# A change to a kernel

A Trainium2 kernel in raw Bass. Each change is traced through the code before it is run; then its result is given, and at the end why.

## The inputs

The reference program's inputs, by name, type and shape:

~~~text
x: float32 [4, 512, 512]
ctx_1024: float32 [4, 512, 256]
g_xattn: float32 [4]
g_ffn: float32 [4]
L0_xattn_in_proj_w: float32 [512, 256]
L0_xattn_conv_w: float32 [512, 1, 4]
L0_xattn_conv_b: float32 [512]
L0_xattn_x_proj_w: float32 [48, 512]
L0_xattn_dt_proj_w: float32 [512, 16]
L0_xattn_dt_proj_b: float32 [512]
L0_xattn_A_log: float32 [512, 16]
L0_xattn_D: float32 [512]
L0_ffn_w_gate: float32 [512, 2048]
L0_ffn_w_up: float32 [512, 2048]
L0_ffn_w_down: float32 [2048, 512]
L1_xattn_Wq: float32 [128, 256]
L1_xattn_bq: float32 [128]
L1_xattn_Wk: float32 [128, 256]
L1_xattn_bk: float32 [128]
L1_ffn_gate_w: float32 [1408, 512]
L1_ffn_up_w: float32 [1408, 512]
L1_ffn_down_w: float32 [512, 1408]
L1_ffn_gate_s: float32 [1408]
L1_ffn_up_s: float32 [1408]
L1_ffn_down_s: float32 [512]
L2_xattn_in_proj_w: float32 [512, 256]
L2_xattn_conv_w: float32 [512, 4]
L2_xattn_conv_b: float32 [512]
L2_xattn_x_proj_w: float32 [48, 512]
L2_xattn_dt_proj_w: float32 [512, 16]
L2_xattn_dt_proj_b: float32 [512]
L2_xattn_A_log: float32 [512, 16]
L2_xattn_D: float32 [512]
L2_ffn_gate_w: float32 [512, 1536]
L2_ffn_up_w: float32 [512, 1536]
L2_ffn_down_w: float32 [1536, 512]
L2_ffn_gate_scale: float32 [1536]
L2_ffn_up_scale: float32 [1536]
L2_ffn_down_scale: float32 [512]
L3_xattn_Wq: float32 [512, 2048]
L3_xattn_Wk: float32 [256, 2048]
L3_xattn_Wv: float32 [256, 2048]
L3_xattn_Wo: float32 [2048, 512]
L3_xattn_gq: float32 [128]
L3_xattn_gk: float32 [128]
L3_ffn_w1: float32 [2048, 512]
L3_ffn_b1: float32 [2048]
L3_ffn_gamma: float32 [2048]
L3_ffn_beta: float32 [2048]
L3_ffn_w2: float32 [512, 2048]
L3_ffn_b2: float32 [512]
~~~

## The kernel

This version passes the check below. Parts that the changes do not touch are left out, as marked.

~~~python
from contextlib import ExitStack
import numpy as np
import concourse.bass as bass
from concourse import mybir
P = 128
B, S, D = 4, 512, 512
CD = 256
NT = S // P
NK = D // P
CK = CD // P
EPS = 1e-5
F32 = mybir.dt.float32
# ... lines 13 to 16 left out
AX = mybir.AxisListType
DI, DS, DC, DR = 512, 16, 4, 16
XP = DR + 2 * DS
NE = DI // P
# ... lines 21 to 24 left out
H, HD = 16, 128
HEAD_COLS = NK * HD + CK * 2 * HD
F3 = 2048
# ... lines 28 to 30 left out
BIT_W = 23600 - NK * F3 // 2
RND = 1.5 * 2.0**23
# ... lines 33 to 50 left out
NROWS = 8 + 3 * D + 3 * F3
def flamingo(nc, x_d, ctx_d, small_d, rows_d, min_d, mdt_d, ffn_d, qk_d, head_d, wo_d, bit_d, out_d, stages=STAGES):
    with ExitStack() as stack:
# ... lines 54 to 57 left out
        xres = sb("xres", B * NT * D)
        ln = sb("ln", NT * D)
        lnT = sb("lnT", NK * S)
        ctx = sb("ctx", CK * S)
        ident = sb("ident", P)
        small = sb("small", NSMALL)
        gates = sb("gates", 16)
        stat = sb("stat", 160)
        idle = sb("idle", 1)
        ones = sb("ones", P)
        down_rows = sb("down_rows", 2 * D)
# ... lines 69 to 72 left out
        arena = room[:, 0:arena_cols]
        ring = room[:, arena_cols:]
        stash = nc.dram_tensor("stash", (3 * B * P, NE * S), F32, kind="Internal").ap()
        scratch = nc.dram_tensor("bc_scratch", (2 * B * 2 * DS, S), F32, kind="Internal").ap()
        ps = stack.enter_context(nc.psum_tensor("ps", [P, 8, 512], F32))
        def split(buf, *pieces):
            at, out = 0, []
            for n in pieces:
                out.append(buf[:, at:at + n])
                at += n
            assert at <= buf.shape[1], (at, buf.shape)
            return out
        def t3(ap, a):
            return ap.rearrange("p (a n) -> p a n", a=a)
# ... lines 87 to 92 left out
        GU, DN = 8 * D, 4 * D
# ... lines 94 to 99 left out
        (m_h, m_z, m_delta, m_du, m_dA0, m_dA1, m_dBu, m_hC0, m_hC1, m_bc0, m_bc1, m_xd, m_pad, m_diag) = split(
            arena[:, :], *[NE * S] * 9, 2 * S, 2 * S, S, NE * (S + DC - 1), NE * P)
        m_u, m_nd, m_e, m_w, m_u2, m_nd2 = split(ring, *[NE * S] * 6)
# ... lines 103 to 105 left out
        (g_y0, g_y1, g_z0, g_z1) = split(arena[:, :], *[NE * S] * 4)
        g_y, g_z = (g_y0, g_y1), (g_z0, g_z1)
        (f_sg0, f_sg1, f_raw, f_abs, f_cmp, f_sum, f_hT0, f_hT1, s_delta, s_du, s_y, s_dA, s_h, s_B, s_C) = split(
            arena[:, :], S, S, 4 * S, 4 * S, 3 * S, 2 * S, 4 * S, 4 * S, *[NE * S] * 5, S, S)
        f_bit, (f_tmp, f_ds) = arena[:, 2 * S:2 * S + BIT_CHUNK], split(arena[:, 10 * S:15 * S], 4 * D, D)
        f_sg, f_hT = (f_sg0, f_sg1), (f_hT0, f_hT1)
        rows_sb = {1: down_rows[:, 0:D], 2: down_rows[:, D:2 * D]}
        SLOT2 = GROUPS[2][0] * TILE_COLS
        (e_w, e_lnT, e_sg0, e_sg1, e_h, e_hT0, e_hT1, e_ds, e_out) = split(
            arena[:, :], TILES[2] * TILE_COLS // 2, 3 * NK * S // 2, S, S, 3 * S, 9 * S // 2, 9 * S // 2, D, D)
        e_w, e_lnT, e_hT0, e_hT1 = (v.bitcast(BF16) for v in (e_w, e_lnT, e_hT0, e_hT1))
        e_sg, e_hT = (e_sg0, e_sg1), (e_hT0, e_hT1)
        e_raw = [ring[:, i * SLOT2:(i + 1) * SLOT2] for i in range(2)]
        e_tmp = ring[:, 2 * SLOT2:]
        (a_w, a_q, a_k, a_P, a_PT) = split(arena[:, :], 2 * CK * P, S, S, 4 * S, 4 * S)
        (h_out, h_w0, h_w1, h_kv0, h_kv1, h_kT0, h_kT1, h_q, h_sq, h_ksq, h_P, h_PT, h_bit0, h_bit1) = split(
            arena[:, 0:BIT_W], H * S, HEAD_COLS, HEAD_COLS, NT * 256, NT * 256, S, S, S, S, NT * HD, 4 * S, 4 * S,
            BIT_PIECE, BIT_PIECE)
        h_bit = (h_bit0, h_bit1)
        h_w, h_kv, h_kT = (h_w0, h_w1), (h_kv0, h_kv1), (h_kT0, h_kT1)
# ... lines 126 to 133 stand in the diff
        def psb(bank, n=1):
            return ps[:, bank:bank + n, :].rearrange("p a n -> p (a n)").bitcast(BF16)
        small_loaded, rows_loaded, x_loaded = sem("small_loaded"), sem("rows_loaded"), sem("x_loaded")
        consts_ready, gates_ready, ident_ready = sem("consts_ready"), sem("gates_ready"), sem("ident_ready")
        x_done = sem("x_done")
        out_stored = sem("out_stored")
        ln_ready = sem("ln_ready")
        tr_done, lnT_ready = sem("tr_done"), sem("lnT_ready")
# ... lines 142 to 171 left out
        h_wo_loaded, h_qss_used = sem("h_wo_loaded"), sem("h_qss_used")
        h_kvp, h_kv_raw, h_ksum, h_kn, h_ktr, h_kT_ready = (
            sem("h_kvp"), sem("h_kv_raw"), sem("h_ksum"), sem("h_kn"), sem("h_ktr"), sem("h_kT_ready"))
        h_qp, h_q_ready, h_qss, h_s, h_max, h_exp, h_P_ready = (
            sem("h_qp"), sem("h_q_ready"), sem("h_qss"), sem("h_s"), sem("h_max"), sem("h_exp"), sem("h_P_ready"))
        h_tr, h_PT_ready, h_pv, h_out_ready, h_proj = (
            sem("h_tr"), sem("h_PT_ready"), sem("h_pv"), sem("h_out_ready"), sem("h_proj"))
        b_b1_loaded, b_rloaded, b_abs_loaded, b_wabs, b_sum = (
            sem("b_b1_loaded"), sem("b_rloaded"), sem("b_abs_loaded"), sem("b_wabs"), sem("b_sum"))
        b_wloaded, b_wq_ready = [sem("b_wloaded0"), sem("b_wloaded1")], sem("b_wq_ready")
        b_xq_ready, b_xtr, b_xT_ready, b_mm1, b_gelu = (
            sem("b_xq_ready"), sem("b_xtr"), sem("b_xT_ready"), sem("b_mm1"), sem("b_gelu"))
# ... lines 184 to 191 left out
        def x_tile(b, t):
            return xres[:, bass.ds(b * (NT * D) + t * D, D)]
# ... lines 194 to 216 left out
        class Chain:
            def __init__(self, eng, sem):
                self.eng, self.sem, self.start, self.k, self.it, self.n = eng, sem, 0, 0, 0, 0
            def link(self, ins):
                ins.then_inc(self.sem, 1)
                self.k += 1
                self.eng.wait_ge(self.sem, self.it * self.n + (self.start + self.k))
# ... lines 224 to 231 left out
            def batches_peeled(self, n, n_last, body):
                self.start += self.k
                def counted(b, last):
                    self.it, self.n, self.k = b, n, 0
                    body(b, last)
                    assert self.k == (n_last if last else n), ("links of the body", last, self.k)
                batches(self.eng, counted)
                self.start, self.k, self.it = self.start + (B - 1) * n + n_last, 0, 0
        block = stack.enter_context(nc.Block())
        @block.sync
        def _(sp):
# ... lines 243 to 248 left out
            sp.dma_start(down_rows[:, :], rows_d[:, 8:8 + 2 * D].partition_broadcast(P)).then_inc(rows_loaded, 16)
            for b in range(B):
                sp.dma_start(t3(xres[:, b * NT * D:(b + 1) * NT * D], NT),
                             x_d[b * S:(b + 1) * S, :].rearrange("(t p) d -> p t d", p=P)).then_inc(x_loaded, 16)
# ... lines 253 to 283 left out
            def gate_mamba(stage):
                sp.wait_ge(x_done, B * stage)
# ... lines 286 to 292 left out
            def ffn(stage, s):
                def body(b):
                    at = 0
                    for g, n in enumerate(GROUPS[s]):
                        if g >= 2:
                            sp.wait_ge(up_done, b * TILES[s] + (TILE_BASE[s] + sum(GROUPS[s][:g - 1])))
                        elif not isinstance(b, int):
                            sp.wait_ge(up_done, b * TILES[s] + (TILE_BASE[s] - sum(GROUPS[s][g + 3:])))
                        elif s:
                            sp.wait_ge(up_done, TILE_BASE[s] - sum(GROUPS[s - 1][g + 3:]))
                        sp.dma_start(ring_gu[g % 2][:, 0:n * 2 * NK * P], ffn_d[s][:, at:at + n * 2 * D]
# ... lines 304 to 308 left out
                        sp.dma_start(ring_dn[g % 2][:, 0:n * D], ffn_d[s][:, at + n * 2 * D:at + n * TILE_COLS]
                                     ).then_inc(dn_loaded[g % 2], 16)
                        at += n * TILE_COLS
                    if s == 1:
                        if not isinstance(b, int):
# ... lines 314 to 323 left out
            def attention1(stage):
                sp.wait_ge(x_done, B * stage)
# ... lines 326 to 329 left out
            def attention3(stage):
                sp.wait_ge(x_done, B * stage)
                sp.dma_start(wo3, wo_d.rearrange("(h p) n -> p h n", p=P)).then_inc(h_wo_loaded, 16)
                load_ctx(0, a_qk, 2 * B)
                def body(b, last):
                    for h in range(H):
                        sp.wait_ge(h_qp, b * H + max(h - 1, 0))
                        sp.dma_start(h_w[h % 2], head_d[h * P:(h + 1) * P, :]).then_inc(h_wloaded[h % 2], 16)
                        if h >= 2:
                            sp.wait_ge(b_wq_ready, b * H + (h - 1))
                        else:
                            sp.wait_ge(b_wq_ready, b * H)
                        sp.dma_start(h_bit[h % 2], bit_d[:, bass.ds(b * BIT_CHUNK + h * BIT_PIECE, BIT_PIECE)]
                                     ).then_inc(b_wloaded[h % 2], 16)
                    if not last:
# ... lines 345 to 351 stand in the diff
                    sp.dma_start(buf, rows_d[:, at:at + n].partition_broadcast(P)).then_inc(arrived, 16)
            plan = [lambda: mamba(0), lambda: ffn(1, 0), lambda: attention1(2), lambda: ffn(3, 1),
                    lambda: gate_mamba(4), lambda: ffn8(5), lambda: attention3(6), lambda: bitnet(7)]
            for run in plan[:stages]:
                run()
            for b in range(B):
                if stages == 8:
                    sp.wait_ge(b_done, NT * (b + 1))
                else:
                    sp.wait_ge(x_done, B * (stages - 1) + b + 1)
                sp.dma_start(out_d[b * S:(b + 1) * S, :].rearrange("(t p) d -> p t d", p=P),
                             t3(xres[:, b * NT * D:(b + 1) * NT * D], NT)).then_inc(out_stored, 16)
            sp.wait_ge(out_stored, 16 * B)
        @block.gpsimd
        def _(pool):
            nc.gpsimd.memset(ident[:, :], 0.0).then_inc(ident_ready, 1)
            pool.wait_ge(ident_ready, 1)
            nc.gpsimd.affine_select(out=ident[:, :], in_=ident[:, :], compare_op=ALU.not_equal, fill=1.0, base=0,
# ... lines 370 to 372 left out
            nc.gpsimd.tensor_copy(identb_, ident[:, :]).then_inc(ident_ready, 1)
            nc.gpsimd.memset(idle[:, :], 0.0).then_inc(ident_ready, 1)
            pool.wait_ge(ident_ready, 5)
            def wait(sem, value, count):
                pool.wait_ge(sem, value)
                pool.wait_ge(zeros_added, count)
                nc.gpsimd.tensor_tensor(idle[:, :], idle[:, :], idle[:, :], ALU.add).then_inc(zeros_added, 1)
            def feed_states(stage, s):
                pool.wait_ge(x_done, B * stage)
# ... lines 382 to 404 left out
            if stages > 1:
                feed_states(1, 0)
            if stages > 3:
                feed_states(3, 1)
            if stages > 1:
                pool.wait_ge(s_y_stored, B * 16 * (2 if stages > 3 else 1))
        @block.scalar
        def _(act):
            chain = Chain(act, act_chain)
# ... lines 414 to 516 left out
            def ffn(stage, s):
                T = TILES[s]
                act.wait_ge(x_done, B * stage)
# ... lines 520 to 538 left out
            def ffn8(stage):
                T, base = TILES[2], TILE_BASE[2]
                act.wait_ge(x_done, B * stage)
# ... lines 542 to 552 left out
            def attention1(stage):
                act.wait_ge(x_done, B * stage)
                P3, PT3 = t3(a_P, NT), t3(a_PT, NT)
                neg, total = stat[:, 64:68], stat[:, 68:72]
                def body(b, last):
                    act.wait_ge(x_done, b + B * stage)
# ... lines 559 to 573 left out
            def attention3(stage):
                P3, PT3 = t3(h_P, NT), t3(h_PT, NT)
                rs, nb, total, gqk = stat[:, 100:104], stat[:, 104:108], stat[:, 108:112], stat[:, 112:113]
                def take_kv(b, h):
                    hh = b * H + h
                    act.wait_ge(h_kvp, hh + 1)
                    act.wait_ge(h_pv, b * H + max(h - 1, 0))
# ... lines 581 to 594 left out
                def body(b, last):
                    for h in range(H):
                        for t in range(NT):
                            act.wait_ge(h_max, (b * H + h) * NT + (t + 1))
                            nc.scalar.activation(P3[:, t, :], ps[:, 4 + t, :], ACT.Exp, bias=nb[:, t:t + 1],
                                                 scale=rs[:, t:t + 1], accum_out=total[:, t:t + 1]).then_inc(h_exp, 1)
# ... lines 601 to 608 left out
                        act.wait_ge(h_pv, b * H + (h + 1))
                        nc.scalar.activation(h_out3[:, h, :], ps[:, 0, :], ACT.Copy).then_inc(h_out_ready, 1)
                    if not last:
                        start(b + 1)
                act.wait_ge(x_done, B * stage)
                start(0)
                batches(act, body)
            def bitnet(stage):
                dq1, sc2, rnd = stat[:, 116:120], stat[:, 132:134], stat[:, 134:135]
                def take_xqT(u):
                    act.wait_ge(b_xtr, u + 1)
                    act.wait_ge(b_mm1, u)
                    nc.scalar.activation(b_xqT, psb(4)[:, 0:D], ACT.Copy).then_inc(b_xT_ready, 1)
                def take_hqT(u):
                    act.wait_ge(b_htr, u + 1)
                    act.wait_ge(b_mm2, u)
                    nc.scalar.activation(b_hqT, psb(5, 2), ACT.Copy).then_inc(b_hT_ready, 1)
# ... lines 626 to 629 left out
                def step(batch, j, first=False, left=B * NT):
                    u = batch * NT + j
                    if left > 1:
                        act.wait_ge(b_mm1, u + 2)
                        if not first:
                            act.wait_ge(b_hq_ready, u)
                        jn = (j + 1) % NT
                        nc.scalar.activation(b_ga[jn % 2], ps[:, 0:4, :], ACT.Gelu, scale=dq1[:, jn:jn + 1]
                                             ).then_inc(b_gelu, 1)
                    if not first:
                        take_hqT(u - 1)
                    scale_up(u, j)
                    if left > 2:
                        take_xqT(u + 2)
                act.wait_ge(x_done, B * stage)
# ... lines 645 to 647 left out
                nc.scalar.activation(b_ga[0], ps[:, 0:4, :], ACT.Gelu, scale=dq1[:, 0:1]).then_inc(b_gelu, 1)
# ... lines 649 to 655 left out
        def _(pe):
# ... lines 657 to 667 left out
            def mamba(stage):
                y3, diag3 = t3(m_dBu, NE), t3(m_diag, NE)
# ... lines 670 to 684 left out
                def body(b, last):
# ... lines 686 to 688 left out
                    for n in range(DS):
                        if n == 0:
                            pe.wait_ge(x_done, b + B * stage)
# ... lines 692 to 715 left out
            def gate_mamba(stage):
                for b in range(B):
                    y3 = t3(g_y[b % 2], NE)
                    pe.wait_ge(g_y_ready, b + 1)
                    if b < 2:
                        pe.wait_ge(x_done, B * stage)
                    else:
                        pe.wait_ge(x_done, B * stage + b - 1)
# ... lines 724 to 727 left out
            def ffn(stage, s):
                T = TILES[s]
                pe.wait_ge(x_done, B * stage)
                transpose_ln(stage, 0)
                def body(b, last):
                    first = [0]
# ... lines 734 to 749 left out
                    def down(g):
# ... lines 751 to 756 left out
                        else:
                            pe.wait_ge(h_ready, b * T + (TILE_BASE[s] + first[g + 1]))
                        if g == 0:
                            pe.wait_ge(x_done, b + B * stage)
# ... lines 761 to 779 left out
            def ffn8(stage):
# ... lines 781 to 783 left out
                pe.wait_ge(x_done, B * stage)
                transpose_ln(stage, 0)
                def body(b, first, last):
                    def gate_up(g):
# ... lines 788 to 790 left out
                        for j in range(n):
                            t = g * n + j
                            for u, (signal, left) in enumerate(((gate_done, sg_ready), (up_done, h_ready))):
                                if t >= 2:
                                    pe.wait_ge(left, b * T + (base + t - 1))
# ... lines 796 to 798 left out
                    def down(g):
# ... lines 800 to 802 left out
                        if g == 0:
                            pe.wait_ge(x_done, b + B * stage)
# ... lines 805 to 828 left out
            def attention1(stage):
# ... lines 830 to 832 left out
                def body(b, last):
                    pe.wait_ge(x_done, b + B * stage)
# ... lines 835 to 853 left out
            def attention3(stage):
                P3, PT3 = t3(h_P, NT), t3(h_PT, NT)
                pe.wait_ge(h_wo_loaded, 16)
                def body(b, last):
# ... lines 858 to 861 left out
                    def keys_values(b, h):
                        _, wkv = weights(h)
                        pe.wait_ge(h_wloaded[h % 2], b * (H // 2 * 16) + (h // 2 + 1) * 16)
                        pe.wait_ge(h_out_ready, b * H + max(h - 1, 0))
                        pe.wait_ge(h_qss_used, b * H + h)
# ... lines 867 to 873 left out
                    def keys_transposed(b, h):
                        pe.wait_ge(h_kn, b * H + (h + 1))
# ... lines 876 to 899 left out
                    for h in range(H):
                        pe.wait_ge(h_kT_ready, b * H + (h + 1))
                        if h == 0:
                            pe.wait_ge(x_done, b + B * stage)
# ... lines 904 to 908 left out
                        for k in range(NT):
                            for t in range(NT):
                                if k == 0:
                                    pe.wait_ge(h_P_ready, (b * H + h) * NT + (t + 1))
                                mm = nc.tensor.transpose(ps[:, 4 + k, t * P:(t + 1) * P], P3[:, t, k * P:(k + 1) * P], ident[:, :])
# ... lines 914 to 917 left out
                        for k in range(NT):
# ... lines 919 to 921 left out
                            mm = nc.tensor.matmul(ps[:, 0, :], kv[:, k, HD:2 * HD], PT3[:, k, :], start=(k == 0), stop=(k == NT - 1))
                        mm.then_inc(h_pv, 1)
                    if not last:
                        start(b + 1)
                    pe.wait_ge(h_out_ready, (b + 1) * H)
# ... lines 927 to 933 left out
                pe.wait_ge(x_done, B * stage)
                pe.wait_ge(b_wabs, B)
                product(ps[:, 0, 0:B], [(ones[:, :], stat[:, 120:120 + B])]).then_inc(b_sum, 1)
# ... lines 937 to 939 left out
            def bitnet(stage):
                w1, w2 = t3(b_w1, NK), t3(b_w2, NF)
                xT, hT = t3(b_xqT, NK), t3(b_hqT, NF)
                xq3, diag3 = t3(b_xq, NT), t3(b_diag, NT)
                def transpose_x(j):
                    for k in range(NK):
                        mm = nc.tensor.transpose(psb(4)[:, k * P:(k + 1) * P], xq3[:, j, k * P:(k + 1) * P], identb_)
                    mm.then_inc(b_xtr, 1)
                def hidden(u, j):
                    pe.wait_ge(b_xT_ready, u + 1)
                    for f in range(4):
                        cols = slice(f * 512, (f + 1) * 512)
                        mm = product(ps[:, f, :], [(xT[:, k, :], w1[:, k, cols]) for k in range(NK)]
                                     + [(diag3[:, j, :], b_b1[:, cols])])
                    mm.then_inc(b_mm1, 1)
                def out(u):
                    pe.wait_ge(b_hq_ready, u + 1)
                    for f in range(NF):
                        mm = nc.tensor.transpose(psb(5, 2)[:, f * P:(f + 1) * P], b_hq[:, f * P:(f + 1) * P], identb_)
# ... lines 959 to 962 left out
                def step(batch, j, first=False, left=B * NT):
                    u = batch * NT + j
                    if not first:
                        out(u - 1)
                    if left > 2:
                        jn = (j + 2) % NT
                        if jn == 0:
                            pe.wait_ge(b_xq_ready, batch + 2)
# ... lines 971 to 976 stand in the diff
                    if u:
                        pe.wait_ge(b_xT_ready, 1)
                    transpose_x(u)
                    if u:
                        pe.wait_ge(b_gelu, 1)
                    hidden(u, u)
                bit_steps(pe, step)
                out(B * NT - 1)
            plan = [lambda: mamba(0), lambda: ffn(1, 0), lambda: attention1(2), lambda: ffn(3, 1),
                    lambda: gate_mamba(4), lambda: ffn8(5), lambda: attention3(6), lambda: bitnet(7)]
            for run in plan[:stages]:
                run()
        @block.vector
        def _(dve):
            v = nc.vector
            chain = Chain(dve, dve_chain)
            link = chain.link
# ... lines 994 to 996 left out
            v.memset(stat[:, 134:135], RND)
            gqk = v.tensor_tensor(stat[:, 112:113], const("gq"), const("gk"), ALU.mult)
            gqk.then_inc(consts_ready, 1)
            dve.wait_ge(ident_ready, 5)
            def rsqrt(out, a, n, tmp):
                half, sq = tmp[:, 0:n], tmp[:, n:2 * n]
                v.tensor_scalar(half, a, -0.5, None, ALU.mult)
                link(v.tensor_scalar(out.bitcast(I32), a.bitcast(I32), 1, None, ALU.logical_shift_right))
                link(v.tensor_scalar(out.bitcast(I32), out.bitcast(I32), -1.0, float(0x5F3759DF), ALU.mult, ALU.add))
                for _ in range(3):
                    link(v.tensor_tensor(sq, out, out, ALU.mult))
                    link(v.tensor_tensor(sq, sq, half, ALU.mult))
                    link(v.scalar_tensor_tensor(out=out, in0=sq, scalar=1.5, in1=out, op0=ALU.add, op1=ALU.mult))
            def layernorm(stage, b):
                st, mv, var, rs, tmp = stat[:, 0:24], stat[:, 24:32], stat[:, 32:36], stat[:, 36:40], stat[:, 40:48]
                for t in range(NT):
                    last = v.bn_stats(st[:, 6 * t:6 * t + 6], x_tile(b, t))
                link(last)
                v.memset(stat[:, 159:160], 0.0)
                for t in range(NT):
                    last = v.bn_aggr(mv[:, 2 * t:2 * t + 2], st[:, 6 * t:6 * t + 6])
                link(last)
                link(v.tensor_scalar(var, mv.rearrange("p (t c) -> p t c", c=2)[:, :, 1], EPS, None, ALU.add))
                rsqrt(rs, var, NT, tmp)
# ... lines 1021 to 1024 left out
                for t in range(NT):
                    last = v.tensor_scalar(ln3[:, t, :], x_tile(b, t), mv[:, 2 * t:2 * t + 1], rs[:, t:t + 1],
                                           ALU.subtract, ALU.mult)
                last.then_inc(ln_ready, 1)
            LN_LINKS = 3 + 11
            def add_x(stage, b, t, product):
                return v.scalar_tensor_tensor(out=x_tile(b, t), in0=product, scalar=tg(stage), in1=x_tile(b, t),
                                              op0=ALU.mult, op1=ALU.add)
            def state_step(s, b, i):
                j, k = divmod(i, 4)
                h3, y3 = t3(s_h, NE), t3(s_y, NE)
                Bn, Cn = (v_.unsqueeze(1).broadcast_to([P, NE, S]) for v_ in (s_B, s_C))
# ... lines 1037 to 1043 left out
                elif k == 1:
                    dve.wait_ge(s_dA_ready, before + 1)
                    dve.wait_ge(s_dBu_ready, before + 1)
                    v.tensor_tensor_scan(s_h, s_dA, s_h, 0.0, ALU.mult, ALU.add).then_inc(s_scan_done, 1)
                elif k == 2:
# ... lines 1049 to 1051 left out
                else:
# ... lines 1053 to 1055 left out
                    v.tensor_tensor(s_y, s_y, s_h, ALU.add).then_inc(s_y_added, 1)
            def mamba(stage):
# ... lines 1058 to 1072 left out
                def softplus(f, m):
# ... lines 1074 to 1082 left out
                    v.tensor_tensor(nd, nd, m_e, ALU.subtract).then_inc(sp_corrected, 1)
                def take_next(f, b):
                    dve.wait_ge(sp_ln, f + 1)
                    dve.wait_ge(sp_corrected, f + 1)
                    v.tensor_tensor(m_delta, m_nd, m_w, ALU.add).then_inc(delta_ready, 1)
                def body(b, last):
                    front_b, front_a = 2 * b + 1, 2 * b + 2
                    for n in range(DS):
# ... lines 1091 to 1095 left out
                        v.tensor_tensor_scan(m_h, m_dA[n % 2], m_dBu, 0.0, ALU.mult, ALU.add).then_inc(scan_done, 1)
# ... lines 1097 to 1129 left out
                    ins.then_inc(x_done, 1)
# ... lines 1131 to 1141 left out
                front = 3 + 1
                n = DS + front + 1 + LN_LINKS
                chain.batches_peeled(n + front + 1, n, body)
            def gate_mamba(stage):
                layernorm(stage, 0)
                for b in range(B):
# ... lines 1148 to 1155 left out
                    ins.then_inc(x_done, 1)
# ... lines 1157 to 1184 left out
            def ffn(stage, s):
                T = TILES[s]
                dve.wait_ge(x_done, B * stage)
# ... lines 1188 to 1192 left out
                def body(b, last):
# ... lines 1194 to 1225 left out
                    for t in range(NT):
# ... lines 1227 to 1229 left out
                        else:
                            tmp = t3(f_tmp, NT)[:, t, :]
                            link(v.tensor_tensor(tmp, ps[:, t, :], f_ds, ALU.mult))
                            ins = v.tensor_tensor(x_tile(b, t), x_tile(b, t), tmp, ALU.add)
                    ins.then_inc(x_done, 1)
                return body
            def run_ffn(stage, s):
# ... lines 1237 to 1239 left out
                dve.wait_ge(x_done, B * (stage + 1))
            def ffn8(stage):
# ... lines 1242 to 1254 left out
                def body(b, first, last):
                    for g in range(4):
                        for j in range(n):
                            t = g * n + j
                            if j == 0 and not (first and g == 0):
# ... lines 1260 to 1265 left out
                            if first and g < 3:
# ... lines 1267 to 1277 left out
                    for t in range(NT):
                        dve.wait_ge(ffn_done, (b + B * 2) * NT + (t + 1))
                        link(v.tensor_tensor(e_out, ps[:, t, :], e_ds, ALU.mult))
                        ins = v.tensor_tensor(x_tile(b, t), x_tile(b, t), e_out, ALU.add)
                        if t < NT - 1:
                            link(ins)
                    ins.then_inc(x_done, 1)
                dve.wait_ge(x_done, B * stage)
# ... lines 1286 to 1292 left out
                links = 4 * 3 + LN_LINKS + 3 + 2 * NT - 1
                chain.start, chain.k = chain.start + chain.k, 0
                with dve.Fori(1, B - 1) as b:
                    chain.start, chain.it, chain.n = chain.start - links, b, links
                    body(b, False, False)
                    assert chain.k == links, chain.k
                chain.start, chain.k, chain.it = chain.start + (B - 1) * links, 0, 0
                body(B - 1, False, True)
                dve.wait_ge(x_done, B * (stage + 1))
            def attention1(stage):
                P3 = t3(a_P, NT)
                neg, total, inv = stat[:, 64:68], stat[:, 68:72], stat[:, 72:76]
                def body(b, last):
                    dve.wait_ge(x_done, b + B * stage)
                    layernorm(stage, b)
                    dve.wait_ge(a_e, b + 1)
                    v.tensor_reduce(neg, ps[:, 4:8, :], AX.X, ALU.max, negate=True).then_inc(a_max, 1)
                    dve.wait_ge(a_exp, b + 1)
                    link(v.reciprocal(inv, total))
                    for t in range(NT):
                        ins = v.tensor_scalar(P3[:, t, :], P3[:, t, :], inv[:, t:t + 1], None, ALU.mult)
                    ins.then_inc(a_P_ready, 1)
                    for t in range(NT):
                        dve.wait_ge(a_x, b * NT + (t + 1))
# ... lines 1317 to 1339 stand in the diff
                    link(v.tensor_copy(bit_sum, ps[:, 0, 0:B]))
                    for i in range(B):
                        pair = i // 2 * 2
                        ins = v.tensor_tensor(bit_mean[:, i:i + 1], bit_sum[:, pair:pair + 1], bit_sum[:, pair + 1:pair + 2], ALU.add)
                    link(ins)
                    link(v.tensor_scalar(bit_mean, bit_mean, 1.0 / (F3 * D), EPS, ALU.mult, ALU.max))
                    v.reciprocal(bit_inv, bit_mean).then_inc(b_sum, 1)
                def round_bit(b, h):
                    w = h_bit[h % 2]
                    dve.wait_ge(b_wloaded[h % 2], b * (H // 2 * 16) + (h // 2 + 1) * 16)
                    link(v.tensor_scalar(w, w, bit_inv[:, bass.ds(b, 1)], RND, ALU.mult, ALU.add))
                    link(v.tensor_scalar(w, w, RND, 1.0, ALU.subtract, ALU.min))
                    v.tensor_scalar(b_w[:, bass.ds(b * BIT_CHUNK + h * BIT_PIECE, BIT_PIECE)], w, -1.0, None, ALU.max
                                    ).then_inc(b_wq_ready, 1)
                def body(b, last):
                    for h in range(H):
                        for t in range(NT):
                            dve.wait_ge(h_s, (b * H + h) * NT + (t + 1))
                            link(v.tensor_reduce(mx[:, t:t + 1], ps[:, 4 + t, :], AX.X, ALU.max, negate=True))
                            v.tensor_tensor(nb[:, t:t + 1], mx[:, t:t + 1], rs[:, t:t + 1], ALU.mult).then_inc(h_max, 1)
                        for t in range(NT):
                            dve.wait_ge(h_exp, (b * H + h) * NT + (t + 1))
                            link(v.reciprocal(inv[:, t:t + 1], total[:, t:t + 1]))
# ... lines 1363 to 1372 stand in the diff
                    ins.then_inc(x_done, 1)
                dve.wait_ge(x_done, B * stage)
# ... lines 1375 to 1420 stand in the diff
                    dve.wait_ge(b_gelu, u + 1)
                    for i in range(4):
                        ins = v.bn_stats(st[:, 6 * i:6 * i + 6], ga[:, i * 512:(i + 1) * 512])
                    link(ins)
                    v.memset(stat[:, 159:160], 0.0)
                    link(v.bn_aggr(mv, st))
                    link(v.tensor_scalar(stat[:, 75:76], mv[:, 1:2], EPS, None, ALU.add))
                    link(v.scalar_tensor_tensor(out=ga, in0=ga, scalar=mv[:, 0:1], in1=b_gamma, op0=ALU.subtract, op1=ALU.mult))
                    rsqrt(rs, stat[:, 75:76], 1, tmp)
                    link(v.scalar_tensor_tensor(out=ga, in0=ga, scalar=rs, in1=b_beta, op0=ALU.mult, op1=ALU.add))
                    mx = stat[:, 78:79]
                    link(v.tensor_reduce(mx, ga, AX.X, ALU.max, apply_absolute_value=True))
                    row_scales(mx, sc2[:, j % 2:j % 2 + 1], dq2[:, j % 2:j % 2 + 1], bit_mean[:, 2:3]
                               ).then_inc(b_scale_ready, 1)
                NORMALIZE = 3 + 1 + 11 + 2 + 2
                def clip(u, j):
                    ga = b_ga[j % 2]
                    dve.wait_ge(b_round, u + 1)
                    dve.wait_ge(b_htr, u)
                    link(v.tensor_scalar(b_hq, ga, RND - 128.0, RND, ALU.max, ALU.subtract))
                    v.tensor_scalar(b_hq, b_hq, 127.0, None, ALU.min).then_inc(b_hq_ready, 1)
                def final(u, j):
                    dve.wait_ge(b_mm2, u + 1)
                    link(v.scalar_tensor_tensor(out=b_tmp, in0=ps[:, 7, :], scalar=dq2[:, j % 2:j % 2 + 1], in1=b_b2,
                                                op0=ALU.mult, op1=ALU.add))
# ... lines 1446 to 1465 stand in the diff
                    chain.start -= n
                    for j in range(NT):
                        step(c, j)
                    assert chain.k == start + n, chain.k - start
                chain.start, chain.k, chain.it = chain.start + n + start + (B - 2) * n, 0, 0
# ... lines 1471 to 1476 stand in the diff
            for run in plan[:stages]:
                run()
def tiles(a, n):
    return a.reshape(n, P, -1).transpose(1, 0, 2).reshape(P, -1)
def pack(x):
    c = np.ascontiguousarray
    small = []
    for layer in ("L0", "L2"):
        w = {k: x[f"{layer}_xattn_{k}"] for k in ("conv_w", "conv_b", "dt_proj_b", "A_log", "D")}
        small += [tiles(w["conv_w"].reshape(DI, DC), NE), tiles(w["conv_b"], NE), tiles(w["dt_proj_b"], NE),
                  tiles(w["A_log"], NE), tiles(w["D"], NE)]
# ... lines 1488 to 1504 left out
    return {
        "x": x["x"].reshape(B * S, D),
        "ctx": c(x["ctx_1024"].reshape(B, S, CK, P).transpose(0, 3, 2, 1).reshape(B * P, CK * S)),
# ... lines 1508 to 1515 left out
        "head": c(np.concatenate([
            x["L3_xattn_Wq"].reshape(NK, P, H, HD).transpose(2, 1, 0, 3).reshape(H, P, -1),
            np.stack([x["L3_xattn_Wk"].reshape(CK, P, H, HD), x["L3_xattn_Wv"].reshape(CK, P, H, HD)], 3)
# ... lines 1519 to 1522 left out
def kernel(**inputs):
# ... lines 1524 to 1529 left out
    out = nc.dram_tensor("out", (B * S, D), F32, kind="ExternalOutput").ap()
# ... lines 1531 to 1533 left out
    return r.results[0]["out"].reshape(B, S, D)
~~~

## The check

Each version is built for the chip and then run in the instruction-level simulator with its race detector on. The run must end, and the outputs must be finite and agree with the reference within bounds. A version can fail by a data race, a semaphore race, a deadlock, NaN or inf, wrong values, a read of memory that it has not written, or a refusal by the build. The simulator fills memory that was never written with NaN and refuses most reads of bytes that still belong to an earlier tile.

## Change 1, to the kernel above

~~~diff
--- before.py
+++ after.py
@@ -126,8 +126,9 @@
         h_out3 = t3(h_out, H)
         wo3 = t3(ring[:, 2 * SLOT - H * D:], H)
         b_w = room[:, BIT_W:BIT_W + NK * F3].bitcast(BF16)
-        (b_b1, b_gamma, b_beta, b_b2, b_ga0, b_ga1, b_hq, b_hqT, b_nx, b_xq, b_xqT, b_diag, b_tmp) = split(
-            arena[:, 0:BIT_W], F3, F3, F3, D, F3, F3, F3 // 2, F3 // 2, NT * D, NT * D // 2, D // 2, NT * P, D)
+        (b_ga0, b_ga1, b_hq, b_hqT, b_tmp) = split(arena[:, 0:H * S], F3, F3, F3 // 2, F3 // 2, D)
+        (b_b1, b_gamma, b_beta, b_b2, b_nx, b_xq, b_xqT, b_diag) = split(
+            arena[:, H * S:BIT_W], F3, F3, F3, D, NT * D, NT * D // 2, D // 2, NT * P)
         b_ga = (b_ga0, b_ga1)
         b_w1, b_w2 = b_w[:, 0:NK * F3], b_w[:, NK * F3:]
         b_xq, b_xqT, b_hq, b_hqT = (v.bitcast(BF16) for v in (b_xq, b_xqT, b_hq, b_hqT))
@@ -345,7 +346,7 @@
                         load_ctx(b + 1, h_kvp, b * H + H)
                 batches(sp, body)
             def bitnet(stage):
-                sp.wait_ge(x_done, B * stage)
+                sp.wait_ge(h_out_ready, B * H)
                 for buf, name, arrived in ((b_b1, "b1", b_b1_loaded), (b_gamma, "gamma", b_rloaded),
                                            (b_beta, "beta", b_rloaded), (b_b2, "b2", b_rloaded)):
                     at, n = ROWS[name]
@@ -971,6 +972,7 @@
                         transpose_x(jn)
                         pe.wait_ge(b_gelu, u + 2)
                         hidden(u + 2, jn)
+                pe.wait_ge(x_done, B * stage)
                 pe.wait_ge(b_xq_ready, 1)
                 pe.wait_ge(b_b1_loaded, 16)
                 for u in range(2):
@@ -1317,23 +1319,63 @@
                         ins = add_x(stage, b, t, ps[:, 4 + t, :])
                     ins.then_inc(x_done, 1)
                 chain.batches(LN_LINKS + 1, body)
+            dq1, dq2, sc2 = stat[:, 116:120], stat[:, 130:132], stat[:, 132:134]
+            bit_mean = stat[:, 124:128]
+            nx3, xq3, diag3 = t3(b_nx, NT), t3(b_xq, NT), t3(b_diag, NT)
+            def row_scales(mx, sc, dequant, weight_mean):
+                link(v.tensor_scalar(mx, mx, EPS, None, ALU.max))
+                link(v.reciprocal(sc, mx))
+                v.tensor_scalar(sc, sc, 127.0, None, ALU.mult)
+                return v.tensor_scalar(dequant, mx, weight_mean, 1.0 / 127.0, ALU.mult, ALU.mult)
+            def bit_front(c):
+                st, mv, var, rs, tmp = stat[:, 0:24], stat[:, 24:32], stat[:, 32:36], stat[:, 36:40], stat[:, 40:48]
+                mx, sc, inv = stat[:, 136:140], stat[:, 140:144], stat[:, 144:148]
+                for t in range(NT):
+                    last = v.bn_stats(st[:, 6 * t:6 * t + 6], x_tile(c, t))
+                link(last)
+                v.memset(stat[:, 159:160], 0.0)
+                for t in range(NT):
+                    last = v.bn_aggr(mv[:, 2 * t:2 * t + 2], st[:, 6 * t:6 * t + 6])
+                link(last)
+                link(v.tensor_scalar(var, mv.rearrange("p (t c) -> p t c", c=2)[:, :, 1], EPS, None, ALU.add))
+                rsqrt(rs, var, NT, tmp)
+                for t in range(NT):
+                    last = v.tensor_scalar(nx3[:, t, :], x_tile(c, t), mv[:, 2 * t:2 * t + 1], rs[:, t:t + 1],
+                                           ALU.subtract, ALU.mult)
+                link(last)
+                link(v.tensor_reduce(mx, nx3, AX.X, ALU.max, apply_absolute_value=True))
+                if not (isinstance(c, int) and c == 0):
+                    dve.wait_ge(b_gelu, c * NT)
+                link(row_scales(mx, sc, dq1, bit_mean[:, 0:1]))
+                link(v.reciprocal(inv, dq1))
+                for t in range(NT):
+                    v.tensor_scalar(diag3[:, t, :], ident[:, :], inv[:, t:t + 1], None, ALU.mult)
+                    last = v.tensor_scalar(nx3[:, t, :], nx3[:, t, :], sc[:, t:t + 1], RND, ALU.mult, ALU.add)
+                link(last)
+                link(v.tensor_scalar(b_xq, b_nx, RND - 128.0, RND, ALU.max, ALU.subtract))
+                v.tensor_scalar(b_xq, b_xq, 127.0, None, ALU.min).then_inc(b_xq_ready, 1)
+            FRONT = 3 + 11 + 2 + 2 + 1 + 3
             def attention3(stage):
                 P3, PT3 = t3(h_P, NT), t3(h_PT, NT)
                 rs, nb, total, inv = stat[:, 100:104], stat[:, 104:108], stat[:, 108:112], stat[:, 76:80]
-                sums, rms, tmp, mx = stat[:, 80:88], stat[:, 88:96], stat[:, 48:64], stat[:, 68:72]
+                ksums, krms, ktmp = stat[:, 80:84], stat[:, 84:88], stat[:, 48:56]
+                qsums, qrms, qtmp = stat[:, 88:92], stat[:, 92:96], stat[:, 56:64]
+                mx = stat[:, 68:72]
                 ksq = t3(h_ksq, NT)
                 def norm_keys(b, h):
                     dve.wait_ge(h_kv_raw, b * H + (h + 1))
                     k = t3(h_kv[h % 2], NT)[:, :, 0:HD]
                     link(v.tensor_tensor(ksq, k, k, ALU.mult))
-                    link(v.tensor_reduce(sums[:, 0:NT], ksq, AX.X, ALU.add))
+                    link(v.tensor_reduce(ksums, ksq, AX.X, ALU.add))
+                    link(v.tensor_scalar(ksums, ksums, 1.0 / HD, EPS, ALU.mult, ALU.add))
+                    rsqrt(krms, ksums, NT, ktmp)
+                    v.tensor_tensor(k, k, krms.unsqueeze(2).broadcast_to([P, NT, HD]), ALU.mult).then_inc(h_kn, 1)
+                def query_scales(b, h):
                     dve.wait_ge(h_qss, b * H + (h + 1))
-                    v.tensor_copy(sums[:, NT:2 * NT], ps[:, 1, 0:NT]).then_inc(h_qss_used, 1)
+                    v.tensor_scalar(qsums, ps[:, 1, 0:NT], 1.0 / HD, EPS, ALU.mult, ALU.add).then_inc(h_qss_used, 1)
                     dve.wait_ge(h_qss_used, b * H + (h + 1))
-                    link(v.tensor_scalar(sums, sums, 1.0 / HD, EPS, ALU.mult, ALU.add))
-                    rsqrt(rms, sums, 2 * NT, tmp)
-                    v.tensor_tensor(k, k, rms[:, 0:NT].unsqueeze(2).broadcast_to([P, NT, HD]), ALU.mult).then_inc(h_kn, 1)
-                    link(v.tensor_scalar(rs, rms[:, NT:2 * NT], HD**-0.5, None, ALU.mult))
+                    rsqrt(qrms, qsums, NT, qtmp)
+                    link(v.tensor_scalar(rs, qrms, HD**-0.5, None, ALU.mult))
                 bit_sum, bit_mean, bit_inv = stat[:, 120:124], stat[:, 124:128], stat[:, 148:152]
                 def bit_scales():
                     dve.wait_ge(b_sum, 1)
@@ -1363,10 +1405,15 @@
                             v.tensor_scalar(P3[:, t, :], P3[:, t, :], inv[:, t:t + 1], None, ALU.mult).then_inc(h_P_ready, 1)
                         if h + 1 < H:
                             norm_keys(b, h + 1)
+                            query_scales(b, h + 1)
                         round_bit(b, h)
                     if not last:
                         layernorm(stage, b + 1)
                         norm_keys(b + 1, 0)
+                        query_scales(b + 1, 0)
+                    elif stages > 7:
+                        dve.wait_ge(h_pv, B * H)
+                        bit_front(0)
                     for t in range(NT):
                         dve.wait_ge(h_proj, b * NT + (t + 1))
                         ins = add_x(stage, b, t, ps[:, 4 + t, :])
@@ -1375,46 +1422,11 @@
                 bit_scales()
                 layernorm(stage, 0)
                 norm_keys(0, 0)
-                KEYS = 3 + 11 + 1
+                query_scales(0, 0)
+                KEYS = 3 + 11 + 11 + 1
                 n = H * (2 * NT + 2) + (H - 1) * KEYS
-                chain.batches_peeled(n + LN_LINKS + KEYS, n, body)
+                chain.batches_peeled(n + LN_LINKS + KEYS, n + (FRONT if stages > 7 else 0), body)
             def bitnet(stage):
-                dq1, dq2, sc2 = stat[:, 116:120], stat[:, 130:132], stat[:, 132:134]
-                bit_mean = stat[:, 124:128]
-                nx3, xq3, diag3 = t3(b_nx, NT), t3(b_xq, NT), t3(b_diag, NT)
-                def row_scales(mx, sc, dequant, weight_mean):
-                    link(v.tensor_scalar(mx, mx, EPS, None, ALU.max))
-                    link(v.reciprocal(sc, mx))
-                    v.tensor_scalar(sc, sc, 127.0, None, ALU.mult)
-                    return v.tensor_scalar(dequant, mx, weight_mean, 1.0 / 127.0, ALU.mult, ALU.mult)
-                def front(c):
-                    st, mv, var, rs, tmp = stat[:, 0:24], stat[:, 24:32], stat[:, 32:36], stat[:, 36:40], stat[:, 40:48]
-                    mx, sc, inv = stat[:, 136:140], stat[:, 140:144], stat[:, 144:148]
-                    for t in range(NT):
-                        last = v.bn_stats(st[:, 6 * t:6 * t + 6], x_tile(c, t))
-                    link(last)
-                    v.memset(stat[:, 159:160], 0.0)
-                    for t in range(NT):
-                        last = v.bn_aggr(mv[:, 2 * t:2 * t + 2], st[:, 6 * t:6 * t + 6])
-                    link(last)
-                    link(v.tensor_scalar(var, mv.rearrange("p (t c) -> p t c", c=2)[:, :, 1], EPS, None, ALU.add))
-                    rsqrt(rs, var, NT, tmp)
-                    for t in range(NT):
-                        last = v.tensor_scalar(nx3[:, t, :], x_tile(c, t), mv[:, 2 * t:2 * t + 1], rs[:, t:t + 1],
-                                               ALU.subtract, ALU.mult)
-                    link(last)
-                    link(v.tensor_reduce(mx, nx3, AX.X, ALU.max, apply_absolute_value=True))
-                    if not (isinstance(c, int) and c == 0):
-                        dve.wait_ge(b_gelu, c * NT)
-                    link(row_scales(mx, sc, dq1, bit_mean[:, 0:1]))
-                    link(v.reciprocal(inv, dq1))
-                    for t in range(NT):
-                        v.tensor_scalar(diag3[:, t, :], ident[:, :], inv[:, t:t + 1], None, ALU.mult)
-                        last = v.tensor_scalar(nx3[:, t, :], nx3[:, t, :], sc[:, t:t + 1], RND, ALU.mult, ALU.add)
-                    link(last)
-                    link(v.tensor_scalar(b_xq, b_nx, RND - 128.0, RND, ALU.max, ALU.subtract))
-                    v.tensor_scalar(b_xq, b_xq, 127.0, None, ALU.min).then_inc(b_xq_ready, 1)
-                FRONT = 3 + 11 + 2 + 2 + 1 + 3
                 def normalize(u, j):
                     ga = b_ga[j % 2]
                     st, mv, rs, tmp = stat[:, 48:72], stat[:, 72:74], stat[:, 74:75], stat[:, 76:78]
@@ -1446,20 +1458,19 @@
                     x = xres[:, bass.ds(u * D, D)]
                     v.scalar_tensor_tensor(out=x, in0=b_tmp, scalar=tg(stage), in1=x, op0=ALU.mult, op1=ALU.add
                                            ).then_inc(b_done, 1)
-                def step(batch, j, first=False, left=B * NT):
+                def step(batch, j, first=False, second=False, left=B * NT):
                     u = batch * NT + j
                     if not first:
                         clip(u - 1, (j - 1) % NT)
+                    if not first and not second:
+                        final(u - 2, j % NT)
                     normalize(u, j)
                     if j == NT - 2 and left > NT:
-                        front(batch + 1)
-                    if not first:
-                        final(u - 1, (j - 1) % NT)
+                        bit_front(batch + 1)
                 dve.wait_ge(x_done, B * stage)
-                front(0)
                 dve.wait_ge(b_rloaded, 48)
                 for j in range(NT):
-                    step(0, j, first=(j == 0))
+                    step(0, j, first=(j == 0), second=(j == 1))
                 n = NT * (1 + NORMALIZE + 1) + FRONT
                 with dve.Fori(1, B - 1) as c:
                     chain.it, chain.n, start = c, n, chain.k
@@ -1471,6 +1482,7 @@
                 for j in range(NT):
                     step(B - 1, j, left=NT - j)
                 clip(B * NT - 1, NT - 1)
+                final(B * NT - 2, NT - 2)
                 final(B * NT - 1, NT - 1)
             plan = [lambda: mamba(0), lambda: run_ffn(1, 0), lambda: attention1(2), lambda: run_ffn(3, 1),
                     lambda: gate_mamba(4), lambda: ffn8(5), lambda: attention3(6), lambda: bitnet(7)]
~~~

### Trace

1. The hunks, in order:
   - The `b_*` split is cut in two: `b_ga0, b_ga1, b_hq, b_hqT, b_tmp` in `arena[:, 0:H * S]`, the rest in `arena[:, H * S:BIT_W]`.
   - Sync `bitnet`: the wait becomes `h_out_ready` at B*H.
   - Tensor `bitnet`: a wait on `x_done` at B*stage is added.
   - Vector: `row_scales` and `bit_front` are hoisted; `norm_keys` is split into `norm_keys` and `query_scales`, with separate `ksums/krms/ktmp` and `qsums/qrms/qtmp`.
   - Vector `attention3`: `query_scales` calls, a last-batch wait on `h_pv` and `bit_front(0)`, new KEYS and `n_last`.
   - Vector `bitnet`: `final` lags by two tiles; one more `final` at the end.

2. Space. BIT_W = 23600 - 4096 = 19504. The first half uses 2048+2048+1024+1024+512 = 6656 of 8192 columns. The second uses 6144+512+2048+1024+256+512 = 10496 of 11312. Both fit.

3. Overlay of the second half on attention3's buffers:

   | New buffer | Columns | Old owner |
   |---|---|---|
   | `b_b1` | 8192-10240 | `h_w0`, `h_w1` |
   | `b_gamma` | 10240-12288 | `h_kv0`, `h_kv1` |
   | `b_beta` | 12288-14336 | `h_kT0`, `h_kT1`, `h_q`, `h_sq` |
   | `b_b2` | 14336-14848 | `h_ksq` |
   | `b_nx` | 14848-16896 | `h_P` |
   | `b_xq`, `b_xqT`, `b_diag` | 16896-18688 | `h_PT` (to 18944) |

   `h_bit0` starts at 18944, so nothing new touches it.

4. Can the row loads land on live data? `sp.wait_ge(h_out_ready, B * H)` needs 64 copies, and the last follows `act.wait_ge(h_pv, b * H + (h + 1))`, which is 64. By then weights, keys, queries and values of head 63 have been consumed by earlier matmuls; the Trainium skill's TensorE page says matmuls start and complete in program order. `h_ksq` was reduced before `h_kn`. The projection still reads `h_out`, columns 0-8192, which the loads avoid. Closed.

5. Can `bit_front(0)` overwrite live `h_P` or `h_PT`? `dve.wait_ge(h_pv, B * H)` follows every transpose of `P3` and every read of `PT3`; the scalar copies into `h_PT` fed those matmuls. Its stat columns are 0-47, 116-119 and 136-147, with 124 read; attention3 uses 48-63, 68-71, 76-112, 120-127 and 148-151. `x_tile(0, t)` was finished in body 0, many linked instructions earlier. `bit_mean` was finished and linked in `bit_scales`, with its successors waited. Closed by the `h_pv` wait.

6. Does that wait deadlock? PE reaches `h_pv` 64 from `h_P_ready`, already issued by the vector queue in head 15. `h_proj` comes later and is awaited later. No cycle.

7. Early `b_xq_ready`: could PE enter bitnet while bank 4 still holds the last projection? `transpose_x` writes `psb(4)`, and `add_x` reads `ps[:, 4 + t, :]`. The new `pe.wait_ge(x_done, B * stage)` is 28, reached by the last batch's final `add_x`. ACT also waits there before writing `b_ga`, on top of `h_out`; `b_hq` and `b_tmp` writes come after the vector wait. Closed.

8. Link counts. `rsqrt` has 2 + 9 = 11. `norm_keys` has 3 + 11 = 14, `query_scales` 11 + 1 = 12, together 26 = KEYS. `bit_front`: 3 + 11 + 2 + 3 (row scales) + 1 + 1 + 1 = 22 = FRONT. Last body: 16*10 + 15*26 + 22, matching `n + FRONT`. The middle bitnet batches keep four clips and four finals, so `n` holds; the first batch is measured through `chain.k`.

9. The split of the key norm. `qsums` is written from `ps[:, 1, 0:NT]` and waited through `h_qss_used` before `rsqrt`. `rs` for head h+1 is rewritten only after all four `h_exp` waits of head h. The old `h_kn` implied that bank 1 had been read; now PE may run `keys_transposed(h)` while vector reads bank 1. Does that transpose write bank 1? Its destination is in lines 876 to 899, left out. Printed: `keys_values` itself waits for `h_qss_used` and `h_out_ready`, so reuse of banks by it has its own guard. Nothing printed puts the transpose in bank 1; this stays open, small.

10. The lag of `final`. Step 2: `clip(1)`, `final(0)`, `normalize(2)`. `final(0)` reads `dq2` slot 0, and `normalize(2)` rewrites slot 0 afterwards, so order is right. Step 15: `clip(14)`, `final(13)`, `normalize(15)`; the tail does `clip(15)`, `final(14)`, `final(15)`. Every tile 0..15 appears once, with slots 0 and 1 matching parity.

11. Bank 7. Previously `final(u-1)` preceded `clip(u)`, so `b_hq_ready` covered its reuse by `out(u)`. Now `clip(u)` precedes `final(u-1)`. Only a wait on `b_done` in `out` would order the next product. Lines 959 to 962 are left out: four lines, which must hold the `b_htr` increment, the `b_hT_ready` wait and the product with `b_mm2`. There is room for a `b_done` wait, and `b_done` counts single tiles. It cannot be read; the suspicion remains the largest.

12. With such a wait, does it cycle? PE `out(u-1)` would need `final(u-2)`, which sits directly after `clip(u-1)` and waits `b_mm2` at u-1, set in PE's previous step. In step 2, `bit_front` waits for `b_gelu` at c*4: ACT needs `hidden(u+1)`, issued in PE step 1, and `b_hq_ready` from `clip(u-1)`, already done. No cycle. The gelu wait also covers reuse of `b_xq`, `b_diag` and `dq1`.

13. Weighing. No printed line gives a fault; counts, overlays and waits close. The riskiest printed new access, `bit_front(0)` writing `h_P`/`h_PT`, is closed by `dve.wait_ge(h_pv, B * H)`. What remains is a possible PSUM race in bank 7 or bank 1, resting on unseen lines. The forecast is a pass, with B as the alternative.

Verdict before the run: it passes the check (chance of passing: 73 in 100).

### Result

The version passed the check.

## Why change 1 passed

A near version failed with a data race:

~~~text
PsumBankConflict: PSUM bank conflict (core 0): PE WRITE(ps) and the earlier DVE READ(ps) both use PSUM bank 4, partitions 0-31, and nothing orders them: the earlier instruction is DVE instruction #5293 and engine PE is only synchronized with DVE instructions through #5292.
[cut]
~~~

From that version to this one:

~~~diff
--- before.py
+++ after.py
@@ -973,4 +973,5 @@
                         pe.wait_ge(b_gelu, u + 2)
                         hidden(u + 2, jn)
+                pe.wait_ge(x_done, B * stage)
                 pe.wait_ge(b_xq_ready, 1)
                 pe.wait_ge(b_b1_loaded, 16)
~~~

The riskiest point is entry into the tensor engine's `bitnet`. `bit_front(0)` now runs in the last body of vector `attention3`, before the loop `ins = add_x(stage, b, t, ps[:, 4 + t, :])`. Its last instruction increments `b_xq_ready`, so `pe.wait_ge(b_xq_ready, 1)` no longer says that the projection banks have been read. In the old code `front(0)` came after `dve.wait_ge(x_done, B * stage)`, so the same wait covered those reads.

The first `transpose_x` writes `psb(4)`, which is bank 4. The added `pe.wait_ge(x_done, B * stage)` asks for 28, reached by the last `add_x` of the last batch, so the reads are ordered first.

The near version lacks exactly that line. Its message has PE writing bank 4 while DVE read #5293 is unordered and PE is synchronized only through #5292. Likely #5292 is the `b_xq_ready` instruction of `bit_front(0)` and #5293 the `add_x` for t = 0, which is issued next.

The rule comes from the message and from the Trainium skill's PSUM page: two engines on one bank and quadrant must be ordered by a semaphore. That page says the chip raises an error and does not stall; the near version on a chip is not run.

The trace in hindsight. The forecast was right. Step 7 decided it: it named `psb(4)`, the `add_x` reads and the added wait at 28, though step 13 ranks the `h_P` overlay as riskier. Step 5's "Its stat columns are 0-47, 116-119 and 136-147" omits column 159, which the `memset` in `bit_front` writes. Its list for attention3 also leaves out the columns 0-47 and 159 of `layernorm`, which that stage calls; they are the columns that `bit_front` reuses, harmlessly, since the same vector queue uses both with a whole body of links between. Step 11's "Only a wait on `b_done`" is too narrow: the bank 7 read in `final` is itself linked and increments `dve_chain`. Steps 9 and 11 rested on left-out lines; the pass settles, for the checker, that banks 1 and 7 are ordered, but not by which line. The other counts hold, among them 10496 columns, KEYS 26 and FRONT 22.

To carry over. When a producer block is hoisted above other reads on its engine, list what its semaphore used to imply to each waiter, and check that another wait restores it before the waiter writes the PSUM banks those reads use.
